# A change to a kernel

A Trainium2 kernel in raw Bass. Each change is traced through the code before it is run; then its result is given, and at the end why.

## The inputs

From the reference program:

~~~python
kernel_name = 'mk_flamingo_gated_d4_seqx_r4_8a89f1'
~~~

The reference program's inputs, by name, type and shape:

~~~text
x: float32 [8, 256, 256]
ctx_768: float32 [8, 256, 192]
mask_BxS_bk0: bool [8, 256]
g_xattn: float32 [4]
g_ffn: float32 [4]
L0_xattn_Wv: float32 [128, 256]
L0_xattn_bv: float32 [128]
L0_xattn_Wt: float32 [128, 192]
L0_xattn_bt: float32 [128]
L0_ffn_router_w: float32 [8, 256]
L0_ffn_router_b: float32 [8]
L0_ffn_w1: float32 [8, 256, 1024]
L0_ffn_b1: float32 [8, 1024]
L0_ffn_w2: float32 [8, 1024, 256]
L0_ffn_b2: float32 [8, 256]
L0_ffn_gamma: float32 [256]
L0_ffn_beta: float32 [256]
L1_xattn_Wq: float32 [256, 256]
L1_xattn_Wkv: float32 [512, 192]
L1_ffn_Wg: float32 [8, 256]
L1_ffn_W1: float32 [8, 682, 256]
L1_ffn_W2: float32 [8, 682, 256]
L1_ffn_W3: float32 [8, 256, 682]
L2_xattn_w_q: float32 [256, 1024]
L2_xattn_w_k: float32 [192, 1024]
L2_xattn_w_v: float32 [192, 1024]
L2_xattn_w_o: float32 [1024, 256]
L2_xattn_b_o: float32 [256]
L2_ffn_gate_w: float32 [8, 256]
L2_ffn_gate_bias: float32 [8]
L2_ffn_w1: float32 [8, 256, 256]
L2_ffn_w3: float32 [8, 256, 256]
L2_ffn_w2: float32 [8, 256, 256]
L2_ffn_sw1: float32 [512, 256]
L2_ffn_sw3: float32 [512, 256]
L2_ffn_sw2: float32 [256, 512]
L3_xattn_Wq: float32 [256, 256]
L3_xattn_bq: float32 [256]
L3_xattn_Wk: float32 [192, 256]
L3_xattn_bk: float32 [256]
L3_xattn_Wv: float32 [192, 256]
L3_xattn_bv: float32 [256]
L3_xattn_Wo: float32 [256, 256]
L3_xattn_bo: float32 [256]
L3_ffn_g_info: float32 [12, 2, 256]
L3_ffn_W_qkv: float32 [256, 768]
L3_ffn_W_proj: float32 [256, 256]
L3_ffn_b_proj: float32 [256]
~~~

## The kernel

This version passes the check below. Parts that the changes do not touch are left out, as marked.

~~~python
import math
from collections import defaultdict
from contextlib import ExitStack
import concourse.bass as bass
from concourse import mybir
F32 = mybir.dt.float32
U8 = mybir.dt.uint8
I32 = mybir.dt.int32
F32R = mybir.dt.float32r
ALU = mybir.AluOpType
ACT = mybir.ActivationFunctionType
AXX = mybir.AxisListType.X
RMAX = bass.bass_isa.ReduceOp.max
P = 128
B, S, D = 8, 256, 256
T = S // P
NT = B * T
DC = D // P
CTX, CK = 192, 96
NH = 16
# ... lines 21 to 29 left out
NE = 8
# ... lines 31 to 41 left out
        self.name, self.qscale = name, qscale
# ... lines 43 to 59 left out
    def __init__(self, name, qscale, mask=False, bias=False, clip=False, own=False):
        self.name, self.qscale, self.mask, self.bias, self.clip, self.own = name, qscale, mask, bias, clip, own
# ... lines 62 to 167 left out
def build(nc, a, out, layers=8):
    ctx = ExitStack()
    with ctx:
        def sb(name, shape, dt=F32):
            return ctx.enter_context(nc.sbuf_tensor(name, shape, dt))
        def under(name, shape, dt=F32):
            with nc.sbuf_tensor(name, shape, dt) as t:
                return t
        def sem(name):
            return ctx.enter_context(nc.semaphore(name))
        bank = [ctx.enter_context(nc.psum_tensor(f"bank{k}", [P, 512], F32)) for k in range(8)]
# ... lines 179 to 186 left out
        maskf = sb("maskf", [P, NT])
        w0v = sb("w0v", [P, DC, HV]); w0t = sb("w0t", [CK, 2, HV])
        b0v = sb("b0v", [P, 1]); b0t = sb("b0t", [P, 1])
        n13 = 2560
# ... lines 191 to 197 stand in the diff
        qxf = w13[:, 1440:1440 + 2 * NX].rearrange("p (j x) -> p j x", j=2)
        raws = {"l1x": raw1, "l3x": raw1, "l3f": raw3}
        wo = {s.name: sb(f"wo_{s.name}", [P, DC, D]) for s in (L3X, L3F)}
        bo = {s.name: sb(f"bo_{s.name}", [P, D]) for s in (L2X, L3X, L3F)}
# ... lines 202 to 229 left out
        ew = under("ew", [P, 2, EW])
        ewl = sb("ewl", [P, 2, EW], F32R)
        w2 = under("w2", [P, 2, EW])
        ewh = sb("ewh", [P, 2, EW], F32R)
        inner = NH * 64
        wo["l2x"] = w2[:, 1, 2 * inner:4 * inner].rearrange("p (c f) -> p c f", c=8)
        w01 = ew[:, 0, 0:DC * F0 // 2 * 2].rearrange("p (c f) -> p c f", c=DC)
        w02 = ew[:, 1, 0:F0 // P * D].rearrange("p (c f) -> p c f", c=F0 // P)
        def weights(e, s, w, part=None):
            flat = e[:, :, :].rearrange("p u w -> p (u w)")
            o, size, up = w % s.ring * expert_size(s.f), expert_size(s.f), expert_size(s.f) - s.ft * D
            return flat[:, slice(o, o + size) if s.parts == 1 else slice(o, o + up) if part == 0 else slice(o + up, o + size)]
# ... lines 242 to 253 left out
        ARENA = 16384
        arena = under("arena", [P, ARENA])
        raw2 = [t.rearrange("p (c f) -> p c f", c=2) for t in
                (arena[:, 13824:13824 + 2 * inner], w2[0:CK, 1, 2 * inner:4 * inner], w2[0:CK, 1, 0:2 * inner])]
        split = sb("split", [P, ARENA], F32R)
        xn = sb("xn", [P, T, D])
        xt = sb("xt", [P, DC, S])
        ct = sb("ct", [CK, 2, S])
# ... lines 262 to 264 left out
        on = [sb(f"on{t}", [P, D]) for t in range(T)]
# ... lines 266 to 274 left out
        for s in (L1F, L2F):
            r = rooms[s.name] = Room()
            n = s.slots * 1024
            r.hid = [(split[:, k * 1024:k * 1024 + 512], split[:, k * 1024 + 512:k * 1024 + 1024])
                     for k in range(s.slots)]
            r.xt = [[split[:, n + k * 2048 + w * 1024:n + k * 2048 + w * 1024 + 1024].rearrange("p (c s) -> p c s", c=DC)
# ... lines 281 to 293 left out
        sil = [sb(f"sil{k}", [P, 512]) for k in range(2)]
        def threes(o, *shape):
            n = math.prod(shape)
            return [split[:, o + k * n:o + (k + 1) * n] for k in range(3)]
        both_ = ewl[:, :, :].rearrange("p u w -> p (u w)")
# ... lines 299 to 306 stand in the diff
        oT2 = w2[:, 0, 2048:4096].rearrange("p (g s) -> p g s", g=8)
        xT2 = ewh[:, 1, 0:1024].rearrange("p (w c s) -> p w c s", w=2, c=DC)
        cT2 = ewh[0:CK, 1, 1024:2048].rearrange("p (w c s) -> p w c s", w=2, c=2)
        tmp = scr[:, 0:D]
        z = scr[:, D:2 * D]
# ... lines 312 to 334 left out
        tri = sb("tri", [P, NE, NE])
        sim = sb("sim", [P, NT]); regm = sb("regm", [P, NT]); ss = sb("ss", [P, 4 * NH])
        kinds = sb("kinds", [P, 2, T, B, 2])
        zeros = sb("zeros", [P, 1, S]); umax = sb("umax", [P, 1])
# ... lines 339 to 350 stand in the diff
                   "xh", "kh", "qh", "um", "ux", "dve")
        packs = {s.name: s for s in (L1X, L3X, L3F)}
        l0x = group("l0x", "fin", "ct", "vt", "vtc", "dots", "dg", "rows", "dve")
        l0f = group("l0f", "yc", "h", "hc", "y", "dve")
        mo = group("mo", "lg", "gd", "ga", "rk", "mk", "sl", "dy", "sc", "gt0", "gt1", "cb",
                   "w0", "w1", "w2", "w3", "w4", "wh", "ws", "xg0", "xg1", "ys0", "ys1", "tp", "xh", "xl",
                   "a", "sil", "prod", "hid", "y", "yo", "dve")
        L2F.base.update(L1F.total)
        sm = group("sim", "q", "sq", "qc", "prod", "sums", "sqrt", "dve", "pool")
        table = nc.dram_tensor("rows_by_expert", (BLOCKS, 512, D), F32, kind="Internal").ap()
        block = ctx.enter_context(nc.Block())
        n_phase = {"l0x": 1, "l0f": 2, "l1x": 3, "l1f": 4, "l2x": 5, "l2f": 6, "l3x": 7, "sim": 8, "l3f": 9}
        order = [["l0x"], ["l0f"], ["l1x"], ["l1f"], ["l2x"], ["l2f"], ["l3x"], ["sim", "l3f"]]
        run = [n for l in order[:layers] for n in l]
        asked, requests = {}, 0
        for n, one in (("l0x", 1 + B), ("l0f", 1 + B), ("l1x", B), ("l1f", 1), ("l2x", B), ("l2f", 1), ("l3x", B),
# ... lines 367 to 372 left out
        def entries(name, n):
            return n + sum(B for k in n_phase if n_phase[k] < n_phase[name] and k not in packs and k != L2X.name)
        def entered(name, n):
            return n + (n_phase[name] - 1) * B
        @block.sync
        def _(sp):
            sp.dma_start(x[:, :, :], a["x"].rearrange("b (t p) d -> p (b t) d", p=P)).then_inc(g["x_in"], 16)
            for dst, src in ((w0v[:, :, :], a["w0v"]), (w0t[:, :, :], a["w0t"]), (b0v[:, :], a["b0v"]),
                             (b0t[:, :], a["b0t"]), (gates_x[:, :], a["g_xattn"].partition_broadcast(P)),
                             (gates_f[:, :], a["g_ffn"].partition_broadcast(P))):
                sp.dma_start(dst, src).then_inc(g["w0_in"], 16)
            def contexts(name, sem_in, sem_used, per):
                if n_phase[name] > 1:
                    sp.wait_ge(g["phase"], n_phase[name] - 1)
                sp.dma_start(ct[:, :, :], a["ctxT"][0, :, :, :]).then_inc(sem_in, 16)
                with sp.Fori(1, B) as n:
                    sp.wait_ge(sem_used, n * per)
                    sp.dma_start(ct[:, :, :], a["ctxT"][n, :, :, :]).then_inc(sem_in, 16)
            contexts("l0x", l0x["ct"], l0x["vt"], 1)
            def load_set(s, w, src):
                n = w - s.shared
                if n < 0:
                    src = src[NE + w, :, :]
                elif n < NE:
                    src = src[n, :, :]
                else:
                    e = sp.value_load(dyni[0:1, 0, n - NE:n - NE + 1], min_val=0, max_val=NE - 1)
                    src = src[bass.ds(e, 1), :, :].rearrange("o p w -> (o p) w")
                up = expert_size(s.f) - s.ft * D
                for part in range(s.parts):
                    cols = slice(0, expert_size(s.f)) if s.parts == 1 else (slice(0, up), slice(up, expert_size(s.f)))[part]
                    sp.dma_start(weights(ew, s, w, part), src[:, cols]).then_inc(mo[s.loaded(w, part)[0]], 16)
            def first_experts(s, src):
                if not s.shared:
                    sp.wait_ge(g["phase"], n_phase[s.name] - 1)
                else:
                    b, k = L2X.place["q", L2X.pairs - 1]
                    sp.wait_ge(wx[f"mp{b}"], k + 1)
# ... lines 411 to 448 left out
            def packing(s):
                m, at = pk, s.base
                sp.wait_ge(g["phase"], n_phase[s.name] - 1)
# ... lines 452 to 455 left out
                def context(n):
                    if n > 0:
                        sp.wait_ge(m["cs"], at["cs"] + 2 * n)
                    sp.dma_start(ct[:, :, :], a["ctxT"][n, :, :, :]).then_inc(m["ct"], 16)
# ... lines 460 to 505 left out
            if "l2x" in run:
                for n in range(B):
                    if n > 0:
                        sp.wait_ge(wx["cs"], 2 * n)
                    sp.dma_start(ct[:, :, :], a["ctxT"][n, :, :, :]).then_inc(wx["ct"], 16)
# ... lines 511 to 517 left out
            sp.wait_ge(g["phase"], len(run))
            sp.dma_start(out.rearrange("b (t p) d -> p (b t) d", p=P), x[:, :, :]).then_inc(g["out_done"], 16)
            sp.wait_ge(g["out_done"], 16)
        @block.gpsimd
        def _(pool):
            nc.gpsimd.memset(ident[:, :], 0.0).then_inc(g["consts"], 1)
            nc.gpsimd.memset(ones[:, :], 1.0).then_inc(g["consts"], 1)
            nc.gpsimd.memset(tri[:, :, :], 1.0).then_inc(g["consts"], 1)
            nc.gpsimd.memset(regm[:, :], 0.0).then_inc(g["consts"], 1)
            nc.gpsimd.memset(zeros[:, :, :], 0.0).then_inc(g["consts"], 1)
            nc.gpsimd.memset(hm[:, :, :], 0.0).then_inc(g["consts"], 1)
            nc.gpsimd.memset(bm[:, :], 0.0).then_inc(g["consts"], 1)
            nc.gpsimd.memset(rsel[:, :], 0.5).then_inc(g["consts"], 1)
            nc.gpsimd.memset(wcol[:, :], 1.0).then_inc(g["consts"], 1)
            nc.gpsimd.memset(mhalf[:, :], -0.5).then_inc(g["consts"], 1)
            nc.gpsimd.memset(minus1[:, :], -1.0).then_inc(g["consts"], 1)
            pool.wait_ge(g["consts"], 11)
            done = [11]
            def select(t, fill, base, pattern, cm, op=ALU.not_equal):
                pool.wait_ge(g["consts"], done[0])
                nc.gpsimd.affine_select(out=t, in_=t, compare_op=op, fill=fill, base=base,
                                        pattern=pattern, channel_multiplier=cm).then_inc(g["consts"], 1)
# ... lines 540 to 549 left out
            pool.wait_ge(g["consts"], done[0])
            nc.gpsimd.memset(strict[:, :], 1.0).then_inc(g["consts"], 1)
            done[0] += 1
            select(strict[:, :], 0.0, 0, [[1, P]], -1, ALU.is_gt)
            pool.wait_ge(g["consts"], done[0])
            nc.gpsimd.memset(within[:, :, :], 1.0).then_inc(g["consts"], 1)
            pool.wait_ge(g["consts"], done[0] + 1)
            nc.gpsimd.memset(within[:, :, 0:1], 0.0).then_inc(g["consts"], 1)
            done[0] += 2
            for e in range(NE):
                for row, value in enumerate((e * XROWS, e * (XROWS // 512) + 1, e, NE * XROWS // 512 + e)):
                    nc.gpsimd.memset(ebase[:, row, e:e + 1], float(value)).then_inc(g["consts"], 1)
                    done[0] += 1
            g["n_consts"] = done[0]
            pool.dma_start(w01, a["w01"]).then_inc(g["w0f_in"], 16)
            pool.dma_start(w02, a["w02"]).then_inc(g["w0f_in"], 16)
            loads = [(b01[:, :], a["b01"]), (b02[:, :], a["b02"].partition_broadcast(P)),
                     (gam[:, :], a["gamma"].partition_broadcast(P)), (bet[:, :], a["beta"].partition_broadcast(P)),
                     (mask_u8[:, :], a["mask"])]
            loads += [(raw1[:, 0, :, :], a["wq_l1x"]), (raw1[0:CK, 1, :, :], a["wk_l1x"]),
# ... lines 570 to 576 stand in the diff
                      (wg1[:, :, :], a["wg1"]), (wg2[:, :, :], a["wg2"]), (gb2[:, :], a["gb2"].partition_broadcast(P)),
                      (wqs[:, :, :], a["wqs"]), (qg[:, :], a["qg"].partition_broadcast(P))]
            for dst, src in loads:
                pool.dma_start(dst, src).then_inc(g["att_in"], 16)
            g["n_loads"] = len(loads)
# ... lines 582 to 584 left out
            def split_packed(s):
                m, at = pk, s.base
                r, raw = (P if s.own else CK), raws[s.name]
                cuts = ((wqs16, P, 0), (wks16, r, 1), (wvs16, r, 2))
                for dst, r, w in cuts:
                    nc.gpsimd.tensor_copy(dst[0:r, 0, :, :], raw[0:r, w, :, :]).then_inc(m["ws"], 1)
                pool.wait_ge(m["ws"], at["ws"] + 3)
                for dst, r, w in cuts:
                    nc.gpsimd.tensor_tensor(dst[0:r, 1, :, :], raw[0:r, w, :, :], dst[0:r, 0, :, :], ALU.subtract)\
                        .then_inc(m["ws"], 1)
            def packing(s):
                m, at = pk, s.base
                pool.wait_ge(g["phase"], n_phase[s.name] - 1)
# ... lines 598 to 603 left out
                for n in range(-3, B):
                    p = n + 3
                    if p < B and not s.own:
                        pool.wait_ge(m["ct"], at["ct"] + 16 * p + 16)
                        if p > 0:
                            used("v", p - 1)
                        nc.gpsimd.tensor_copy(cT16[:, 0, :, :], ct[:, :, :]).then_inc(m["cs"], 1)
                        pool.wait_ge(m["cs"], at["cs"] + 2 * p + 1)
                        nc.gpsimd.tensor_tensor(cT16[:, 1, :, :], ct[:, :, :], cT16[:, 0, :, :], ALU.subtract)\
                            .then_inc(m["cs"], 1)
# ... lines 614 to 626 left out
            def mixture(s):
                m, r, at = mo, rooms[s.name], s.base
                def split_set(w):
                    for part in range(s.parts):
# ... lines 631 to 634 left out
                        nc.gpsimd.tensor_copy(high, whole).then_inc(m["wh"], 1)
                        pool.wait_ge(m["wh"], at["wh"] + k + 1)
                        nc.gpsimd.tensor_tensor(low, whole, high, ALU.subtract).then_inc(m["ws"], 1)
                all_rows = table.rearrange("b s d -> (b s) d")
                pool.wait_ge(g["phase"], n_phase[s.name] - 1)
# ... lines 640 to 648 left out
                            all_rows, bass.IndirectOffsetOnAxis(ap=sli[:, w, t:t + 1], axis=0), r.all[:, t, :], None)\
                            .then_inc(m["sc"], 16)
                if not s.shared:
                    pool.dma_start(*later2[0]).then_inc(g["w2a_in"], 16)
# ... lines 653 to 658 stand in the diff
                    pool.wait_ge(m["y"], at["y"] + 2 * 14)
                    for dst, src in later2[1:3]:
                        pool.dma_start(dst, src).then_inc(g["w2b_in"], 16)
                elif "l3x" in run:
                    pool.wait_ge(g["w3_in"], 16 * 3)
# ... lines 664 to 670 left out
            def wide(s):
                m = wx
                def context(n):
# ... lines 674 to 676 left out
                    pool.wait_ge(m["ct"], 16 * n + 16)
                    nc.gpsimd.tensor_copy(cT2[:, 0, :, :], ct[:, :, :]).then_inc(m["cs"], 1)
                    pool.wait_ge(m["cs"], 2 * n + 1)
                    nc.gpsimd.tensor_tensor(cT2[:, 1, :, :], ct[:, :, :], cT2[:, 0, :, :], ALU.subtract)\
                        .then_inc(m["cs"], 1)
                def normalise(i):
                    total = esum[:, i % NH, :]
                    pool.wait_ge(m["e"], i + 1)
                    nc.gpsimd.tensor_tensor(total, total, minus1[:, 0:T], ALU.pow).then_inc(m["psum"], 1)
                    pool.wait_ge(m["psum"], i + 1)
                    p3 = probs[i % 4].rearrange("p (t k) -> p t k", t=T)
                    nc.gpsimd.tensor_tensor(p3, p3, total.rearrange("p (t o) -> p t o", o=1).broadcast_to([P, T, S]),
                                            ALU.mult).then_inc(m["pn"], 1)
                pool.wait_ge(m["wl"], 3)
                context(0)
# ... lines 692 to 697 stand in the diff
                        root({"asked": asked[s.name]}, n + 1, rstd[:, :], rstd[:, :], mhalf[:, 0:T])
                        if n + 2 < B:
                            gather(L1F, n + 2)
                    if i % 16 == 6 and 1 <= (i + 10) // 16 < B:
# ... lines 702 to 704 left out
            for name in run:
# ... lines 706 to 715 left out
                elif name in packs:
                    packing(packs[name])
                elif name in mixes:
                    mixture(mixes[name])
# ... lines 720 to 725 stand in the diff
                else:
                    wide(L2X)
        @block.vector
        def _(dve):
            V = nc.vector
            stt, ts, tt = V.scalar_tensor_tensor, V.tensor_scalar, V.tensor_tensor
# ... lines 732 to 734 left out
            def stats(ch, m, k, srcs):
                for t, src in enumerate(srcs):
                    ins = V.bn_stats(bst[:, t, :], src)
# ... lines 738 to 757 left out
            def normalise(n, b):
                for t in range(T):
                    r = bass.ds(n * T + t, 1)
                    ts(xnb(b, t), x[:, n * T + t, :], mva[:, r, 0], rstda[:, r],
                       ALU.subtract, ALU.mult).then_inc(g["xn"], 1)
            def add_to_x(n, t, branch, scalar):
                return stt(x[:, n * T + t, :], branch, scalar, x[:, n * T + t, :], ALU.mult, ALU.add)
            def combine(s, n, ch):
                dve.wait_ge(mo[f"gt{n % 2}"], s.base[f"gt{n % 2}"] + 64 * (n // 2 + 1))
                for w in range(2):
                    for t in range(T):
                        r = n * T + t
                        ins = stt(x[:, r, :], rooms[s.name].back[:, n % 2, t, w, :], gw[s.name][:, w, r:r + 1], x[:, r, :],
# ... lines 771 to 773 left out
            def similarity():
# ... lines 775 to 800 left out
                V.memset(idle[:, 0:1], 0.0).then_inc(g["phase"], 1)
            def feed_forward():
# ... lines 803 to 805 left out
                def step(n, b, first, last):
# ... lines 807 to 816 left out
                    for t in range(T):
                        ch.link(ts(zs[t], zs[t], mv[:, t, 0:1], rstd[:, t:t + 1], ALU.subtract, ALU.mult))
# ... lines 819 to 822 left out
                V.memset(idle[:, 0:1], 0.0).then_inc(g["phase"], 1)
            def wide(s, gi):
                m = wx
# ... lines 826 to 838 left out
                def normal(n):
# ... lines 840 to 842 left out
                    for t in range(T):
                        ts(xn[:, t, :], x[:, n * T + t, :], mv[:, t, 0:1], rstd[:, t:t + 1],
                           ALU.subtract, ALU.mult).then_inc(g["xn"], 1)
                def maximum(i):
                    dve.wait_ge(m["s"], i + 1)
                    V.tensor_reduce(nmax[:, i % NH, :], bank[i % 2][:, :].rearrange("p (t k) -> p t k", t=T),
                                    AXX, ALU.max, negate=True).then_inc(m["mx"], 1)
                def turned(j):
                    dve.wait_ge(m["pT"], j + 1)
                    if j >= 4:
                        dve.wait_ge(m["pv"], (j - 4) // 2 + 1)
                    V.tensor_copy(probT[j % 4], bank[2 + j % 2][:, :]).then_inc(m["pTc"], 1)
                def low_keys(u):
                    from_, done, _ = made(("k", u))
                    dve.wait_ge(m["kh"], u + 1)
# ... lines 858 to 872 stand in the diff
                    if n > 0:
                        made(("q", 4 * n - 1))
                    tt(xT2[:, 1, :, :], from_[:, :].rearrange("p (c s) -> p c s", c=DC), xT2[:, 0, :, :], ALU.subtract)\
                        .then_inc(done, 1)
                def finish(n):
# ... lines 878 to 880 left out
                    tt(halves(sum_), halves(from_[:, :]),
                       bo[s.name][:, :].rearrange("p (o d) -> p o d", o=1).broadcast_to([P, T, D]), ALU.add).then_inc(done, 1)
                    dve.wait_ge(done, count)
                    ch.link(stt(x[:, n * T:(n + 1) * T, :], halves(sum_), tgx[:, gi:gi + 1], x[:, n * T:(n + 1) * T, :],
                                ALU.mult, ALU.add))
                combine(L1F, 0, ch)
                statistics(0)
                normal(0)
                for i in range(s.FIRST, s.last):
                    if 0 <= i < s.heads:
                        maximum(i)
                    if 0 <= i - s.LAG < s.heads:
                        turned(i - s.LAG)
                    for what, n in s.jobs(i - 1):
                        if what == "k":
# ... lines 896 to 909 left out
                V.memset(idle[:, 0:1], 0.0).then_inc(g["phase"], 1)
            def packing(s, gi):
                m, at = pk, s.base
                ch = Chain(dve, m["dve"], at["dve"])
                gate = (tgf if s.own else tgx)[:, gi:gi + 1]
# ... lines 915 to 929 left out
                def normal(n):
# ... lines 931 to 935 left out
                    for t in range(T):
                        ts(xn[:, t, :], x[:, n * T + t, :], mv[:, t, 0:1], rstd[:, t:t + 1],
                           ALU.subtract, ALU.mult).then_inc(g["xn"], 1)
                def maximum(n, h):
# ... lines 940 to 942 left out
                    V.tensor_reduce(nmf[:, c, :, j, r], bank[s.banks[i % len(s.banks)]][:, :]
                                    .rearrange("p (t k) -> p t k", t=T), AXX, ALU.max, negate=True).then_inc(m["mx"], 1)
                def maxima(n, c):
                    dve.wait_ge(m["mx"], at["mx"] + n * NH + 8 * c + 8)
# ... lines 947 to 956 left out
                    tt(low, whole, high, ALU.subtract).then_inc(m["nh"], 1)
                def low_part(what, n, hl, bias=None):
# ... lines 959 to 971 left out
                    src = from_[:, :].rearrange("p (k s) -> p k s", k=2)
                    if what == "q" and s.own:
# ... lines 974 to 980 left out
                        tt(qx[:, 1, :, :], qxf[:, :, :], qx[:, 0, :, :], ALU.subtract).then_inc(m["ux"], 1)
                    high, low = hl[:, 0, :, :], hl[:, 1, :, :]
                    if bias is None:
                        tt(low, src, high, ALU.subtract).then_inc(m[parts], 1)
# ... lines 985 to 996 left out
                def register_rows(n):
# ... lines 998 to 1003 left out
                    tt(onx[n % 4].rearrange("p (h e) -> p h e", h=NH), ov[:, :, 0:16],
                       rec[0:NX, :].rearrange("p (h o) -> p h o", o=1).broadcast_to([NX, NH, 16]), ALU.mult).then_inc(done, 1)
                def outputs(n, t):
# ... lines 1007 to 1009 left out
                    scale = recs[:, t, :].rearrange("p (h o) -> p h o", o=1).broadcast_to([P, NH, 16])
# ... lines 1011 to 1024 left out
                    tt(on[t][:, :].rearrange("p (h e) -> p h e", h=NH), z4[:, :, 0:16], scale, ALU.mult).then_inc(done, 1)
                def finish(n):
                    from_, done, count = made("y", n)
                    halves = lambda t: t.rearrange("p (t d) -> p t d", t=T)
                    tt(halves(both[:, :]), halves(from_[:, :]),
                       bo[s.name][:, :].rearrange("p (o d) -> p o d", o=1).broadcast_to([P, T, D]), ALU.add).then_inc(done, 1)
# ... lines 1031 to 1086 left out
            def mixture(s, gi):
# ... lines 1088 to 1211 left out
                if not s.shared and "l2x" in run:
                    for k, w in enumerate((2, 1, 0)):
                        dve.wait_ge(wx["wh"], k + 1)
                        dst = (wq2, wk2, wv2)[w]
                        tt(dst[:, 1, :, :], raw2[w], dst[:, 0, :, :], ALU.subtract).then_inc(wx["wl"], 1)
# ... lines 1217 to 1221 left out
                V.memset(idle[:, 0:1], 0.0).then_inc(g["phase"], 1)
            def guide():
# ... lines 1224 to 1233 left out
                def step(n, b, first, last):
# ... lines 1235 to 1239 left out
                    tt(gprod.rearrange("p (t d) -> p t d", t=T), bank[b][:, :].rearrange("p (t d) -> p t d", t=T),
                       qg[:, :].rearrange("p (o d) -> p o d", o=1).broadcast_to([P, T, D]), ALU.mult)                        .then_inc(sm["prod"], 1)
# ... lines 1242 to 1286 left out
                V.memset(idle[:, 0:1], 0.0).then_inc(g["phase"], 1)
            dve.wait_ge(g["x_in"], 16)
            dve.wait_ge(g["tanh"], 2)
            dve.wait_ge(g["consts"], g["n_consts"])
            similarity()
            dve.wait_ge(g["att_in"], 16 * g["n_loads"])
# ... lines 1293 to 1312 left out
        def _(act):
            A = nc.scalar.activation
            def copy(dst, src):
                return A(dst, src, ACT.Copy)
            def turned(name, n, b=0, first_bank=6):
                act.wait_ge(g["xnT"], entries(name, n) + 1)
                copy(xtb[b][:, :, :], bank[first_bank + b][:, :].rearrange("p (c s) -> p c s", c=DC))\
                    .then_inc(g["xt"], 1)
            def similarity():
                turned("l0x", 0)
                def step(n, b, first, last):
# ... lines 1324 to 1326 left out
                    for k, bias in enumerate((b0v, b0t)):
                        A(qT[:, k, :], bank[k][:, 0:S], ACT.Identity, bias=bias[:, 0:1]).then_inc(l0x["vtc"], 1)
                    for k, bias in enumerate((b0v, b0t)):
                        A(kT[:, k, :], bank[k][:, 0:S], ACT.Square, bias=bias[:, 0:1]).then_inc(l0x["vtc"], 1)
                steps(act, step)
            def feed_forward():
                turned("l0f", 0, 0, 4)
                def step(n, b, first, last):
                    for j in range(F0 // P):
                        act.wait_ge(l0f["h"], n * (F0 // P) + j + 1)
                        A(hid0[:, j, :], bank[j % 4][:, 0:S], ACT.Relu, bias=b01[:, j:j + 1]).then_inc(l0f["hc"], 1)
# ... lines 1338 to 1340 left out
            def wide(s):
                m = wx
# ... lines 1343 to 1345 left out
                    return bank[s.rooms[b]], m[f"mf{b}"]
                def groups(t):
                    return t[:, :].rearrange("p (g s) -> p g s", g=2)
                def high_keys(u):
# ... lines 1350 to 1361 stand in the diff
                        act.wait_ge(m["pv"], 4 * (u // 2 - 2))
                    copy(values2[u // 2 % 3][:, u % 2, :], from_[:, :]).then_inc(done, 1)
                def high_rows(n):
                    from_, _ = made(("x", n))
                    if n > 0:
                        made(("q", 4 * n - 1))
                    copy(xT2[:, 0, :, :], from_[:, :].rearrange("p (c s) -> p c s", c=DC)).then_inc(m["xh"], 1)
                def exponent(i):
                    h = i % NH
                    act.wait_ge(m["mx"], i + 1)
                    if i >= 4:
                        act.wait_ge(m["pT"], i - 3)
                    for t in range(T):
                        ins = A(probs[i % 4][:, t * S:(t + 1) * S], bank[i % 2][:, t * S:(t + 1) * S], ACT.Exp,
                                bias=nmax[:, h, t:t + 1], accum_out=esum[:, h, t:t + 1])
                    ins.then_inc(m["e"], 1)
                def gathered(u):
                    act.wait_ge(m["pv"], 2 * u + 2)
                    if u >= 4:
                        made(("y", u // 4 - 1))
                    copy(oT2[:, u % 4 * 2:u % 4 * 2 + 2, :], groups(bank[4])).then_inc(m["oc"], 1)
# ... lines 1383 to 1396 left out
            def packing(s):
# ... lines 1398 to 1404 left out
                def turned(n):
# ... lines 1406 to 1409 left out
                    copy(xT16[:, 0, :, :], halves(from_)).then_inc(m["xh"], 1)
# ... lines 1411 to 1428 left out
                def maxima(n, c):
# ... lines 1430 to 1432 left out
                    copy(nmT[c][:, :], from_[0:16, 0:S]).then_inc(done, 1)
                def register_exponent(n):
# ... lines 1435 to 1438 left out
                    A(pu, from_[0:NX, 0:S], ACT.Exp, bias=umax[0:NX, 0:1]).then_inc(done, 1)
                def register_probs(n):
# ... lines 1441 to 1443 left out
                    copy(puT, from_[:, 0:T * NX].rearrange("p (t x) -> p t x", t=T)).then_inc(done, 1)
                def outputs(n):
# ... lines 1446 to 1448 left out
                    copy(oT3[:, :, :, :], from_[:, :].rearrange("p (t c q) -> p t c q", t=T, c=DC)).then_inc(done, 1)
                def gathered(n, f):
                    act.wait_ge(m["pv"], at["pv"] + n * 4 + 2 * f + 2)
                    if n > 0 and f == 0:
                        made("z1", n - 1)
                    copy(oT16[:, 2 * f:2 * f + 2, :], halves(bank[4])).then_inc(m["oc"], 1)
                def exponent(n, h):
                    i = n * NH + h
                    act.wait_ge(m["st"], at["st"] + i + 1)
                    if i >= 8:
                        act.wait_ge(m["pv"], at["pv"] + (i - 8) // 4 + 1)
                    A(pT16[i % 8][:, :], bank[2 + h % 2][:, :], ACT.Exp, scale=s.qscale).then_inc(m["e"], 1)
                if s.bias:
                    from_, done = made("bt", 0)
                    copy(oT3[:, 0, :, :], from_[:, 0:DC * P].rearrange("p (c q) -> p c q", c=DC)).then_inc(done, 1)
                if s.own:
                    from_, done = made("masks", 0)
                    copy(masks[:, :, :], halves(from_[0:16, :])).then_inc(done, 1)
# ... lines 1467 to 1492 left out
            def mixture(s):
# ... lines 1494 to 1499 left out
                A(sel[:, :, :], sel[:, :, :], ACT.Exp).then_inc(m["ga"], 1)
                def high_part(k):
                    act.wait_ge(m["tp"], at["tp"] + k + 1)
                    for c in range(DC):
                        copy(r.xt[k % 2][0][:, c, :], bank[6 + c][:, :]).then_inc(m["xh"], 1)
# ... lines 1505 to 1530 left out
                if not s.shared and "l2x" in run:
                    act.wait_ge(g["w2a_in"], 16)
                    act.wait_ge(g["w2b_in"], 16 * 2)
                    for w in (2, 1, 0):
                        dst = (wq2, wk2, wv2)[w]
# ... lines 1536 to 1548 left out
            act.wait_ge(g["w0_in"], 16 * 6)
            A(tgx[:, :], gates_x[:, :], ACT.Tanh).then_inc(g["tanh"], 1)
            A(tgf[:, :], gates_f[:, :], ACT.Tanh).then_inc(g["tanh"], 1)
            similarity()
            act.wait_ge(g["consts"], g["n_consts"])
            act.dma_start(table.rearrange("b s d -> (b s) d").rearrange("(p k) d -> p k d", p=P),
                          zeros[:, 0:1, :].broadcast_to([P, BLOCKS * 512 // P, D])).then_inc(g["zero"], 16)
            act.wait_ge(g["att_in"], 16 * g["n_loads"])
# ... lines 1557 to 1568 left out
        def _(pe):
            mm, tr = nc.tensor.matmul, nc.tensor.transpose
            def mm3(out_, ab, cd, start, stop):
                (ah, al), (bh, bl) = ab, cd
                mm(out_, al, bh, start=start, stop=False)
                mm(out_, ah, bl, start=False, stop=False)
                return mm(out_, ah, bh, start=False, stop=stop)
# ... lines 1576 to 1582 left out
            def similarity():
# ... lines 1584 to 1589 left out
                def step(n, b, first, last):
# ... lines 1591 to 1595 left out
                    pe.wait_ge(l0x["ct"], n * 16 + 16)
# ... lines 1597 to 1638 left out
            def wide(s):
# ... lines 1640 to 1648 left out
                def keys(u):
                    pe.wait_ge(m["cs"], 2 * (u // 4) + 2)
                    to, done = room(("k", u))
                    for k in range(2):
                        c0 = (u % 4 * 2 + k) * P
                        for c in range(2):
                            ins = mm3(to[:, k * S:(k + 1) * S], [wk2[:, w, c, c0:c0 + P] for w in range(2)],
                                      [cT2[:, w, c, :] for w in range(2)], c == 0, c == 1)
                    ins.then_inc(done, 1)
                def queries(u):
                    filled(("x", u // 4))
                    to, done = room(("q", u))
                    for k in range(2):
                        c0 = (u % 4 * 2 + k) * P
                        for c in range(DC):
                            ins = mm3(to[:, k * S:(k + 1) * S], [wq2[:, w, c, c0:c0 + P] for w in range(2)],
                                      [xT2[:, w, c, :] for w in range(2)], c == 0, c == DC - 1)
                    ins.then_inc(done, 1)
                def values_of(u):
                    pe.wait_ge(m["cs"], 2 * (u // 4) + 2)
                    to, done = room(("v", u))
                    t, c0 = u % 2, u // 2 % 2 * 512
                    for c in range(2):
                        ins = mm3(to[:, :], [cT2[:, w, c, t * P:(t + 1) * P] for w in range(2)],
# ... lines 1673 to 1681 left out
                def projected(n, t):
                    to, done = room(("y", n))
                    if t == 0:
                        pe.wait_ge(g["w2c_in"], 16)
                        pe.wait_ge(m["oc"], 4 * n + 4)
                    for c in range(8):
                        ins = mm(to[:, t * D:(t + 1) * D], oT2[:, c, t * P:(t + 1) * P], wo[s.name][:, c, :],
                                 start=c == 0, stop=c == 7)
                    if t == T - 1:
# ... lines 1691 to 1706 stand in the diff
                    if j >= 2:
                        pe.wait_ge(m["pTc"], j - 1)
                    for kt in range(T):
                        for t in range(T):
# ... lines 1711 to 1713 left out
                    ins.then_inc(m["pT"], 1)
                def values(gr):
                    pe.wait_ge(m["pTc"], 2 * gr + 2)
# ... lines 1717 to 1720 left out
                    if gr >= 2 and gr % 2 == 0:
                        pe.wait_ge(m["oc"], u)
                    for kt in range(T):
                        for j in range(2):
                            h = 2 * gr + j
                            ins = mm(bank[4][j * 64:j * 64 + 64, gr % 2 * S:gr % 2 * S + S],
                                     values2[u // 2 % 3][:, kt, h % 8 * 64:h % 8 * 64 + 64],
                                     probT[h % 4][:, kt * S:(kt + 1) * S], start=kt == 0, stop=kt == T - 1)
                    ins.then_inc(m["pv"], 1)
                pe.wait_ge(g["phase"], n_phase[s.name] - 1)
                pe.wait_ge(m["wl"], 3)
# ... lines 1732 to 1749 left out
            def packing(s):
                m, at = pk, s.base
                kr = P if s.own else CK
                kvs = xT16 if s.own else cT16
# ... lines 1754 to 1764 left out
                def split_in(n):
                    if s.own:
                        pe.wait_ge(m["xs"], at["xs"] + n + 1)
                    else:
                        pe.wait_ge(m["cs"], at["cs"] + 2 * n + 2)
# ... lines 1770 to 1807 left out
                def scores(n, h):
# ... lines 1809 to 1812 left out
                    if i >= len(s.banks):
                        pe.wait_ge(m["mx"], at["mx"] + i + 1 - len(s.banks))
# ... lines 1815 to 1837 left out
                def values(n, gr):
# ... lines 1839 to 1843 left out
                    if gr % 2 == 0 and f >= 1:
                        pe.wait_ge(m["oc"], at["oc"] + f)
# ... lines 1846 to 1963 left out
            def mixture(s, wg):
# ... lines 1965 to 1991 left out
                def turned(k):
                    if k < s.first:
                        src = r.all[:, 4 * k:4 * k + 4, :]
                    else:
                        q, n = s.rows_in(k)
                        pe.wait_ge(m[q], n)
                        src = r.rows[(k - s.first) % 2]
# ... lines 1999 to 2144 left out
~~~

## The check

Each version is built for the chip and then run in the instruction-level simulator with its race detector on. The run must end, and the outputs must be finite and agree with the reference within bounds. A version can fail by a data race, a semaphore race, a deadlock, NaN or inf, wrong values, a read of memory that it has not written, or a refusal by the build. The simulator fills memory that was never written with NaN and refuses most reads of bytes that still belong to an earlier tile.

## Change 1, to the kernel above

~~~diff
--- before.py
+++ after.py
@@ -191,7 +191,8 @@
         w13 = under("w13", [P, n13])
         rows13 = sb("rows13", [P, n13], F32R)
         raw1 = w13[:, 0:6 * D].rearrange("p (w c f) -> p w c f", w=3, c=DC)
-        raw3 = sb("raw3", [P, 3, DC, D])
+        raw3 = under("raw3", [P, 3, DC, D])
+        rows3 = sb("rows3", [P, 3 * DC * D], F32R)
         onx = [w13[0:NX, b * D:(b + 1) * D] for b in range(4)]
         pu = w13[0:NX, 1024:1280]
         puT = w13[:, 1280:1280 + T * NX].rearrange("p (t x) -> p t x", t=T)
@@ -299,8 +300,10 @@
         wq2, wk2 = (both_[0:r, 4 * inner * k:4 * inner * (k + 1)].rearrange("p (w c f) -> p w c f", w=2, c=2)
                     for k, r in ((0, P), (1, CK)))
         wv2 = split[0:CK, 8192:8192 + 4 * inner].rearrange("p (w c f) -> p w c f", w=2, c=2)
-        keys2 = [t.rearrange("p (w g s) -> p w g s", w=2, g=2) for t in threes(0, 4 * S)]
-        queries2 = [t.rearrange("p (w g s) -> p w g s", w=2, g=2) for t in threes(3072, 4 * S)]
+        keys2 = [t.rearrange("p (e w g s) -> p e w g s", e=2, w=2, g=2) for t in threes(0, 8 * S)]
+        queries2 = [[t[:, o + e * 512:o + e * 512 + 512].rearrange("p (g s) -> p g s", g=2) for e in range(2)]
+                    for t, o in ((split, 6144), (rows3, 0))]
+        queries2.append([t[:, o:o + 512].rearrange("p (g s) -> p g s", g=2) for t, o in ((split, 7168), (rows3, 1024))])
         values2 = [arena[:, 12288 + k * 1024:13312 + k * 1024].rearrange("p (t n) -> p t n", t=T) for k in range(3)]
         probs = [w2[:, 0, k * 512:k * 512 + 512] for k in range(4)]
         probT = [arena[:, 7680:8192], arena[:, 15360:15872], sil[0][:, :], sil[1][:, :]]
@@ -339,12 +342,12 @@
         hm = sb("hm", [P, 2, NH]); bm = sb("bm", [P, NH]); rsel = sb("rsel", [P, NREG]); wcol = sb("wcol", [P, 1])
         def xnb(b, t):
             return xn[:, t, :] if b == 0 else on[t][:, :]
-        names = ("x_in", "w0_in", "w0f_in", "att_in", "consts", "tanh", "phase", "out_done", "w3_in", "w2a_in", "w2b_in", "w2c_in",
+        names = ("x_in", "w0_in", "w0f_in", "att_in", "consts", "tanh", "phase", "out_done", "w3_in", "w2a_in", "w2b_in", "w2c_in", "w4_in",
                  "xn", "xnT", "xt", "rq", "rd", "zero", "masked")
         g = {n: sem(n) for n in names}
         def group(p, *ns):
             return {n: sem(f"{p}_{n}") for n in ns}
-        wx = group("l2x", "ct", "cs", "wh", "wl", "xh", "kh", "qh", "s", "mx", "e", "psum", "pn", "pT", "pTc", "pv", "oc", "dve",
+        wx = group("l2x", "ct", "cs", "wh", "wl", "xh", "kh", "kz", "qh", "s", "mx", "e", "psum", "pn", "pT", "pTc", "pv", "oc", "dve",
                    "mp0", "mp1", "mp2", "mf0", "mf1", "mf2")
         pk = group("pk", "ct", "cs", "xs", "ws", "qs", "ks", "st", "s", "e", "cl", "oc", "pv", "ones", "pl0", "pl1", "pl2", "kl0", "kl1", "kl2",
                    "nl00", "nl01", "nl10", "nl11", "mx", "nh", "mp0", "mp1", "mp2", "mf0", "mf1", "mf2",
@@ -570,7 +573,7 @@
                       (raw1[0:CK, 2, :, :], a["wv_l1x"])]
             later = [(raw1[:, 0, :, :], a["wq_l3x"]), (raw1[0:CK, 1, :, :], a["wk_l3x"]), (raw1[0:CK, 2, :, :], a["wv_l3x"])]
             later2 = [(raw2[0], a["wq_l2x"]), (raw2[1], a["wk_l2x"]), (raw2[2], a["wv_l2x"]), (wo["l2x"], a["wo_l2x"])]
-            loads += [(raw3[:, 0, :, :], a["wq_l3f"]), (raw3[:, 1, :, :], a["wk_l3f"]), (raw3[:, 2, :, :], a["wv_l3f"])]
+            later3 = [(raw3[:, 0, :, :], a["wq_l3f"]), (raw3[:, 1, :, :], a["wk_l3f"]), (raw3[:, 2, :, :], a["wv_l3f"])]
             loads += [(bo[n][:, :], a[f"bo_{n}"].partition_broadcast(P)) for n in ("l2x", "l3x", "l3f")]
             loads += [(wo[n][:, :, :], a[f"wo_{n}"]) for n in ("l3x", "l3f")]
             loads += [(bq3[:, :], a["bq3"]), (bk3[:, :], a["bk3"]), (bv3[:, :], a["bv3"].partition_broadcast(P)),
@@ -653,6 +656,8 @@
                 else:
                     for dst, src in later:
                         pool.dma_start(dst, src).then_inc(g["w3_in"], 16)
+                    for dst, src in later3:
+                        pool.dma_start(dst, src).then_inc(g["w4_in"], 16)
                 for w in range(s.ring, s.sets):
                     split_set(w)
                 if not s.shared:
@@ -692,6 +697,12 @@
                 root({"asked": asked[s.name]}, 1, rstd[:, :], rstd[:, :], mhalf[:, 0:T])
                 pool.dma_start(*later2[3]).then_inc(g["w2c_in"], 16)
                 gather(L1F, 2)
+                pool.wait_ge(g["phase"], n_phase[s.name] - 1)
+                for u in range(3):
+                    for e in range(2):
+                        other = slice(64 - 64 * e, 128 - 64 * e)
+                        nc.gpsimd.tensor_copy(keys2[u][other, e, 1, :, :], zeros[other, :, :].broadcast_to([64, 2, S]))\
+                            .then_inc(m["kz"], 1)
                 for i in range(s.FIRST, s.heads):
                     if i % 16 == 3 and 1 <= (i + 13) // 16 < B:
                         n = (i + 13) // 16
@@ -720,6 +731,7 @@
                 elif name == "sim":
                     root(sm, 1, rstda[:, :], rstda[:, :], mhalf[:, 0:NT])
                     root(sm, 2, ss[:, 0:NH], ss[:, 0:NH], mhalf[:, 0:NH])
+                    pool.wait_ge(g["w4_in"], 16 * 3)
                     split_packed(L3F)
                     pool.wait_ge(sm["dve"], SIM_STEPS_BEFORE)
                     nc.gpsimd.partition_all_reduce(ss[:, 2:4], ss[:, 0:2], P, RMAX).then_inc(sm["pool"], 1)
@@ -858,15 +870,20 @@
                     if u >= 3:
                         dve.wait_ge(m["s"], 4 * (u - 2))
                     src = from_[:, :].rearrange("p (g s) -> p g s", g=2)
-                    tt(keys2[u % 3][:, 1, :, :], src, keys2[u % 3][:, 0, :, :], ALU.subtract).then_inc(done, 1)
+                    for e in range(2):
+                        own = slice(64 * e, 64 * e + 64)
+                        ins = tt(keys2[u % 3][own, e, 1, :, :], src[own, :, :], keys2[u % 3][own, e, 0, :, :], ALU.subtract)
+                    ins.then_inc(done, 1)
                 def low_queries(u):
                     from_, done, _ = made(("q", u))
                     dve.wait_ge(m["qh"], u + 1)
                     if u >= 3:
                         dve.wait_ge(m["s"], 4 * (u - 2))
                     src = from_[:, :].rearrange("p (g s) -> p g s", g=2)
-                    stt(queries2[u % 3][:, 1, :, :], src, s.qscale, queries2[u % 3][:, 0, :, :], ALU.mult, ALU.subtract)\
-                        .then_inc(done, 1)
+                    for e in range(2):
+                        own, other, to = slice(64 * e, 64 * e + 64), slice(64 - 64 * e, 128 - 64 * e), queries2[u % 3][e]
+                        ins = stt(to[other, :, :], src[own, :, :], s.qscale, to[own, :, :], ALU.mult, ALU.subtract)
+                    ins.then_inc(done, 1)
                 def low_rows(n):
                     from_, done, _ = made(("x", n))
                     dve.wait_ge(m["xh"], n + 1)
@@ -1350,12 +1367,19 @@
                     from_, _ = made(("k", u))
                     if u >= 3:
                         act.wait_ge(m["s"], 4 * (u - 2))
-                    copy(keys2[u % 3][:, 0, :, :], groups(from_)).then_inc(m["kh"], 1)
+                    for e in range(2):
+                        own = slice(64 * e, 64 * e + 64)
+                        copy(keys2[u % 3][64 - 64 * e:128 - 64 * e, e, 0, :, :], groups(from_)[own, :, :])
+                        ins = copy(keys2[u % 3][own, e, 0, :, :], groups(from_)[own, :, :])
+                    ins.then_inc(m["kh"], 1)
                 def high_queries(u):
                     from_, _ = made(("q", u))
                     if u >= 3:
                         act.wait_ge(m["s"], 4 * (u - 2))
-                    A(queries2[u % 3][:, 0, :, :], groups(from_), ACT.Copy, scale=s.qscale).then_inc(m["qh"], 1)
+                    for e in range(2):
+                        own = slice(64 * e, 64 * e + 64)
+                        ins = A(queries2[u % 3][e][own, :, :], groups(from_)[own, :, :], ACT.Copy, scale=s.qscale)
+                    ins.then_inc(m["qh"], 1)
                 def values_of(u):
                     from_, done = made(("v", u))
                     if u >= 6:
@@ -1691,16 +1715,17 @@
                         ins.then_inc(done, 1)
                 def scores(i):
                     u, k, e = i // 4, i // 2 % 2, i % 2
+                    if i == 0:
+                        pe.wait_ge(m["kz"], 6)
                     if i % 4 == 0:
                         filled(("k", u))
                         filled(("q", u))
                     if i >= 2:
                         pe.wait_ge(m["e"], i - 1)
-                    r = slice(64 * e, 64 * e + 64)
-                    for t in range(T):
-                        ins = mm3(bank[i % 2][:, t * S:(t + 1) * S],
-                                  [queries2[u % 3][r, w, k, t * P:(t + 1) * P] for w in range(2)],
-                                  [keys2[u % 3][r, w, k, :] for w in range(2)], True, True)
+                    for t in range(T):
+                        for w in range(2):
+                            ins = mm(bank[i % 2][:, t * S:(t + 1) * S], queries2[u % 3][e][:, k, t * P:(t + 1) * P],
+                                     keys2[u % 3][:, e, w, k, :], start=w == 0, stop=w == 1)
                     ins.then_inc(m["s"], 1)
                 def turn_probs(j):
                     pe.wait_ge(m["pn"], j + 1)
~~~

### Trace

1. The hunks, in order.
 - Allocation: `raw3` becomes an `under` tensor, with `rows3` (F32R, 1536 columns) over the same bytes.
 - `keys2`: three slots of 8*S = 2048 columns of `split`, indexed `[p, e, w, g, s]`. `queries2`: per slot, a list of two `[p, g, s]` tiles, taken from `split` and `rows3`.
 - Semaphores `w4_in` and `kz` are added.
 - The `raw3` DMAs leave `loads` and become `later3`, issued in the shared mixture.
 - Pool in `wide`: a phase wait and six zero copies into `keys2`.
 - Pool in `sim`: a wait on `w4_in`.
 - DVE: `low_keys` and `low_queries` work on half partitions; the queries' low part is written to the other half.
 - ACT: `high_keys` makes four copies, `high_queries` two.
 - PE: `scores` waits for `kz` and issues two K=128 matmuls per t instead of one `mm3`.

2. Space. `raw3` is 3*2*256 = 1536 fp32, or 6144 bytes per partition. `rows3` is also 1536 elements of four bytes. `under` releases its tensor on return, and `rows3` is the next allocation, so the two coincide and the footprint does not grow. `sb("raw3", ...)` previously took the same bytes. Two semaphores are added; the printed groups total well below the 256 per core that the Trainium skill gives.

3. Ranges in `split`. Keys are at 0..2048, 2048..4096 and 4096..6144. Query slot 0 has e=0 at 6144..6656 and e=1 at 6656..7168. Slot 1 is `rows3` 0..512 and 512..1024. Slot 2 is `split` 7168..7680 and `rows3` 1024..1536. The next printed user is `probT[0]`, `arena[:, 7680:8192]`; then come `wv2` at 8192..12288, `values2` at 12288..15360 and `probT[1]` at 15360..15872. None of these overlap.

4. Does something else alive in l2x hold 6144..7680, which keys and queries did not use before? `gather(L1F, n + 2)` fills `rooms[...].back` during l2x. It is indexed `[:, n % 2, t, w, :]`, which is 2*2*2*256 = 2048 columns as one view. The gaps in the arena left by the other printed l2x users are 6144..7680 (1536 columns) and 15872..16384 (512), so a contiguous 2048 fits in neither. The definitions of `back` and `sum_` are left out; no printed line places anything there.

5. Arithmetic of the score. For e=0, own = 0:64 and other = 64:128. ACT writes qh to `to[0:64]`, DVE writes ql = src*qscale - qh to `to[64:128]`. Key w=0 has kh in both halves; key w=1 has kl in 0:64 and zero in 64:128. The w=0 matmul gives qh·kh + ql·kh and the w=1 matmul adds qh·kl + ql·0. These are exactly the three products of the old `mm3`. For e=1 the halves swap, with the same result. Head selection by `k` and `e` is unchanged.

6. PSUM flags. For t=0, `start` at w=0 and `stop` at w=1 write columns 0..256; then t=1 starts on 256..512. The second `start` clears the whole bank's bits, but the t=0 group is already complete and only bits are cleared, not data. This closes by the PSUM page of the Trainium skill. Shapes are `[128,128]` stationary, `[128,256]` moving and `[128,256]` out; both operands are F32R.

7. Legality of the shifted writes. `copy(keys2[u % 3][64 - 64 * e:128 - 64 * e, ...], groups(from_)[own, :, :])` reads partitions 0:64 of PSUM and writes 64:128 of SBUF (e=0). The `stt` reads `src[own]` in PSUM and `to[own]` in SBUF, and writes `to[other]`. The Trainium skill, for VectorE, tracks the input and output start quadrants separately in its held rule, so different starts are an ordinary case there. Its hang clause needs two SBUF tensor inputs in different quadrants; each `stt` and `tt` here has one SBUF and one PSUM tensor input. For ScalarE the skill does not say more. Every slice is 64 partitions starting at 0 or 64.

8. The zero copies. `zeros[other, :, :]` is `[64,1,256]`, broadcast to `[64,2,256]`; the output has the same shape. Input and output are SBUF on the same partitions. `zeros` was set under `consts`, which Pool waited for. Six copies increment `kz` by one each, and PE waits for 6 at i=0, the full total; nothing else increments it. Slots 0, 1 and 2 are all covered by that wait.

9. Are the zeros safe from later writes, and from earlier readers? DVE writes w=1 only on `own`, ACT writes w=0 only, so `other`, w=1 is never rewritten in l2x. Earlier use of these bytes includes L1F's `hid` in `split`. The added `pool.wait_ge(g["phase"], n_phase[s.name] - 1)` is a wait for 4, which DVE posts at the end of the L1F mixture. PE's l2x also starts behind that same phase wait. DVE posts phase 4 before entering `wide`, and the root before this wait already needs DVE's l2x statistics, so no cycle arises.

10. Slot reuse. At u=3, ACT waits `s` >= 4, which is the end of scores 0..3, the readers of slot 0. At u=4 it waits for 8. At u=31 it waits for 116, the end of u=28. DVE has the same waits. All these equal the last reader of u-3.

11. Increments on the last of several instructions. `kh` is on ACT's fourth copy, `qh` on the second; ACT and DVE are strict FIFO per the skill, and increments fire on the completion of that instruction. Does DVE read a half that an earlier copy wrote, for example `keys2[own, 0, 0]`, under the increment of a later copy? The same form exists in `exponent`, where only t=1 increments `e` while Pool consumes both halves. FIFO execution on one datapath orders it. DVE's `done` then covers ACT for PE through `kh` or `qh`, and also releases the PSUM room after both engines' reads.

12. The moved load. In the l2f mixture Pool waits phase 5 first, so all score reads of `rows3` have finished: the last `finish` needs the projection of values that depend on every score. `later3` sits in the same `else` as `later`, the shared mixture L2F. Three DMAs raise `w4_in` to 48, and `sim` waits for 16*3 before `split_packed(L3F)` reads `raws["l3f"]`. `n_loads` is `len(loads)`, so the `att_in` totals follow. The first access to `rows3` is in l2x, when no DMA into it is pending.

13. Could a consumer of `raw3` come earlier? `raws` is read by `split_packed`; the L3F call printed is in `sim`, phase 8. Other uses are in left-out lines, none suggested by the printed ones.

14. Weighing. The riskiest new access is the query storage at `split` 6144..7680 together with `rows3`; step 4's size argument and step 12's phase wait close it as far as printed lines go. The zeros are closed by `pe.wait_ge(m["kz"], 6)`. No fault is found; the forecast is a pass, with residual risk in the left-out room layout.

Verdict before the run: it passes the check (chance of passing: 83 in 100).

### Result

The version failed with a data race.

~~~text
RaceCondition: Serialization hazard (Pool instruction with Q7 core 4 reading SBUF partitions 64-79 then Pool instruction with Q7 core 0 reading SBUF partitions 64-79): the earlier instruction completes at semaphore $202 >= 128 and engine Pool has only waited for $202 >= 64 when the current instruction issues; two Q7 cores both reading, or both writing, the same 16 SBUF partitions at the same time can corrupt data and hang the Pool engine (seen on trn2 hardware). Make the Pool engine wait for the earlier instruction's completion before it issues the current one.
Earlier instruction:
I-2031 :  PL DMACopy out=[dt.float32@w13_set+768:[[2560, 128], [1, 256]]] in=[dt.float32@rows_by_expert_set:[[256, 20480], [1, 256]], dt.int32@sli_set+21:[[32, 128], [1, 1]], R[Pool_last_index_2029]] queue=qPoolDynamic mode=Copy oob_is_err=True cce_op=AluOpType.bypass single_packet=False ant_dge_precooked=False  update:S[mo_gt0]+=16
Current instruction:
I-2033 :  PL TensorCopy wait:S[phase]>=4 out=[dt.float32r@split_set+1049088:[[16384, 64], [1, 512]]] in=[dt.float32@zeros_set+16384:[[256, 64], [0, 2], [1, 256]]]  update:S[l2x_kz]++1
~~~

## Trying a fix

The message pairs two reads by Pool. The earlier is the gather I-2031 from `gather(L1F, 2)`, whose core 4 reads partitions 64-79 of `sli`; it completes at `mo_gt0` 128, and Pool has waited only for 64. The current one is the first added zero copy, I-2033, with u = 0 and e = 0. Its `zeros[other, :, :]` starts at partition 64. Q7 cores count from the operand's start, so core 0 reads 64-79. The phase wait does not cover the gather. The `other` slice set the fault off; all three e = 0 copies have it, and a later full-height Pool instruction could clash with them in turn. A repair must keep each core on its own partitions. Copies of all 128 partitions do, without waits around every neighbour. They also touch the `own` halves, so `low_keys` must then wait for `kz`.

~~~diff
--- before.py
+++ after.py
@@ -701,6 +701,5 @@
                 for u in range(3):
                     for e in range(2):
-                        other = slice(64 - 64 * e, 128 - 64 * e)
-                        nc.gpsimd.tensor_copy(keys2[u][other, e, 1, :, :], zeros[other, :, :].broadcast_to([64, 2, S]))\
+                        nc.gpsimd.tensor_copy(keys2[u][:, e, 1, :, :], zeros[:, :, :].broadcast_to([P, 2, S]))\
                             .then_inc(m["kz"], 1)
                 for i in range(s.FIRST, s.heads):
@@ -867,4 +866,6 @@
                 def low_keys(u):
                     from_, done, _ = made(("k", u))
+                    if u == 0:
+                        dve.wait_ge(m["kz"], 6)
                     dve.wait_ge(m["kh"], u + 1)
                     if u >= 3:
~~~

Every zero copy now starts at partition 0, so core 4 handles 64-79 in the gather and in the copies alike. The count stays six, and DVE's wait at u = 0 orders all low key writes after the zeros; ACT writes only w = 0. The new wait could deadlock only if Pool needed DVE work after `low_keys(0)` first; statistics and `combine(L1F, 0, ch)` precede it. Left-out gather waits and a fault hidden so far, perhaps around `raw3`, remain the risk. Chance of passing: 77 in 100.

The patched version passed the check.

The pass bears out the rule: with all six copies starting at partition 0, Pool's cores keep their own partitions and no wait on the gather is needed. The patch cures the fault; the patched version was not run on a chip. It zeroes twice the bytes and gives up the overlap of these copies with the first `low_keys`. The two hunks passed together, so the run proves neither alone. The try's remark on the gather's waits rested on left-out lines. Its "A repair must keep each core on its own partitions." is too strict: the message itself names the other repair, a Pool wait for the gather's completion before the copy is issued.

## Why change 1 failed

The rule that decides is the message's: two Q7 cores must not both read, or both write, the same 16 SBUF partitions at the same time. Where two Pool instructions would put different cores on them, Pool must wait for the earlier one's completion before it issues the later. The GPSIMD page of the Trainium skill adds that consecutive Pool instructions are no barrier between cores. Before the change, the printed Pool compute instructions of `wide` all started at partition 0. The hazard is real on trn2: on a chip the data could be corrupted or the Pool engine could hang.

The trace in hindsight. Step 8 stopped short. Its "Input and output are SBUF on the same partitions." is true, but the step checked only shapes, the earlier setting of `zeros` and the count of six. It did not ask which Pool instruction could still be in flight on those partitions, and never mapped the start of 64 to cores. Step 9 examined earlier users of the `split` bytes, but not Pool's own instruction in flight.

The printed code showed both sides: `gather(L1F, 2)` just above the added lines, and `other = slice(64 - 64 * e, 128 - 64 * e)`, starting at 64 for e=0. The wait for `64 * (n // 2 + 1)` in `combine` is DVE's, not Pool's. The scatter's `ap=sli[:, w, t:t + 1]` showed full-height indices read for an indirect DMA.

Step 11 leaned on `exponent` having the same form. Strict FIFO issue does not by itself state that the earlier copy's write has landed. The patched version keeps those ACT copies and the check faulted nothing there, which settles nothing about the chip.

Step 14 ranked storage overlap as the main risk and missed this one. Its "The zeros are closed by `pe.wait_ge(m["kz"], 6)`" is false as a closing step: that wait covers only PE's reads of the zeros, not the Pool copies that write them.

To carry over. When a change adds a Pool compute instruction whose operand starts above partition 0, count its Q7 cores from that start. Compare them with the cores of the Pool instructions before and after it that may be in flight at the same time, an indirect DMA reading its offsets included. Where different cores both read, or both write, the same 16 partitions, look for a Pool-side wait on the earlier instruction's completion.
